# A change to a kernel

A Trainium2 kernel in raw Bass. Each change is traced through the code before it is run; then its result is given, and at the end why.

## The inputs

The reference program's inputs, by name, type and shape:

~~~text
x: float32 [16, 256, 128]
ctx_1024: float32 [16, 64, 128]
mask_BxS2_bf1: bool [16, 64]
L0_xattn_Wq: float32 [1024, 128]
L0_xattn_Wkv: float32 [2048, 128]
L0_xattn_Wout: float32 [128, 1024]
L0_xattn_b_out: float32 [128]
L0_ffn_Wqkv: float32 [6, 128, 3072]
L0_ffn_q_scale: float32 [6, 64]
L0_ffn_k_scale: float32 [6, 64]
L0_ffn_Wo: float32 [6, 1024, 128]
L0_ffn_ln_g: float32 [6, 128]
L0_ffn_ln_b: float32 [6, 128]
L0_ffn_W1: float32 [6, 128, 682]
L0_ffn_b1: float32 [6, 682]
L0_ffn_W2: float32 [6, 341, 128]
L0_ffn_b2: float32 [6, 128]
L1_xattn_projection: float32 [32, 128]
L1_ffn_clip_x: float32 [1]
L1_ffn_clip_down: float32 [1]
L1_ffn_w_gate: float32 [352, 128]
L1_ffn_w_up: float32 [352, 128]
L1_ffn_w_down: float32 [128, 352]
L2_xattn_Wk1: float32 [128, 128]
L2_xattn_Wq1: float32 [128, 128]
L2_xattn_Wv1: float32 [128, 128]
L2_xattn_Wk2: float32 [128, 128]
L2_xattn_Wq2: float32 [128, 128]
L2_xattn_Wv2: float32 [128, 128]
L2_xattn_W1: float32 [128, 128]
L2_xattn_b1: float32 [128]
L2_xattn_W2: float32 [128, 128]
L2_xattn_b2: float32 [128]
L2_xattn_gamma: float32 [128]
L2_xattn_beta: float32 [128]
L2_ffn_W_fc: float32 [512, 128]
L2_ffn_ln_w: float32 [512]
L2_ffn_ln_b: float32 [512]
L2_ffn_W_proj: float32 [128, 512]
L3_xattn_W: float32 [128, 128]
L3_xattn_b: float32 [128]
L3_ffn_Ws: float32 [128, 8]
L3_ffn_bs: float32 [8]
L3_ffn_W1: float32 [8, 128, 512]
L3_ffn_b1: float32 [8, 512]
L3_ffn_W2: float32 [8, 512, 128]
L3_ffn_b2: float32 [8, 128]
~~~

## The kernel

This version passes the check below. Parts that the changes do not touch are left out, as marked.

~~~python
from contextlib import ExitStack
import numpy as np
import concourse.bass as bass
from concourse import mybir
F32 = mybir.dt.float32
BF16 = mybir.dt.bfloat16
I32 = mybir.dt.int32
U8 = mybir.dt.uint8
ALU = mybir.AluOpType
# ... lines 10 to 15 stand in the diff
PASS_TILES = PASS_TOK // 128
PASSES = BATCH * SEQ // PASS_TOK
HEADS, HEAD_DIM = 16, 64
INNER = HEADS * HEAD_DIM
GROUP = 8
PAIRS = HEADS // 2
ROUND = 12582912.0
RSQRT_SEED = 1597463007.0
class Chain:
    def __init__(self, engine, semaphore):
        self.engine, self.semaphore, self.count = engine, semaphore, 0
    def link(self, instruction):
        instruction.then_inc(self.semaphore, 1)
        self.count += 1
        self.engine.wait_ge(self.semaphore, self.count)
    def mark(self, instruction):
        instruction.then_inc(self.semaphore, 1)
        self.count += 1
    def wait(self):
        self.engine.wait_ge(self.semaphore, self.count)
    def reset(self):
        self.engine.wait_ge(self.semaphore, self.count)
        self.engine.sem_clear(self.semaphore)
        self.count = 0
def clear(nc, semaphores):
    with nc.Block() as block:
        @block.sync
        def _(sp):
            for semaphore in semaphores:
                sp.sem_clear(semaphore)
# ... lines 46 to 50 left out
        last = vector.scalar_tensor_tensor(out, work, 1.5, out, ALU.add, ALU.mult)
# ... lines 52 to 54 left out
def alone(engine):
    engine.nop(nofuse=True)
def over(ap, shape):
    return ap.unsqueeze(len(ap.shape)).broadcast_to(shape)
def layer_norm_tiles(nc, dve, chain, source, out, work, eps=1e-5):
# ... lines 60 to 66 left out
    chain.link(nc.vector.tensor_scalar(var[:, 0, :], mv[:, :, 1], eps, None, ALU.add))
    chain.link(rsqrt(nc.vector, chain, var[:, 1, :], var[:, 0, :], var[:, 2, :]))
    for t in range(PASS_TILES):
        last = nc.vector.tensor_scalar(out(t), source(t), mv[:, t, 0:1], var[:, 1, t:t + 1], ALU.subtract, ALU.mult)
# ... lines 71 to 77 stand in the diff
    PASS_CHUNKS = 2 * PASS_TILES
    with ExitStack() as ctx:
        def sb(name, shape, dt=F32):
            return ctx.enter_context(nc.sbuf_tensor("x_" + name, shape, dt))
        used = []
        def sem(name):
            used.append(ctx.enter_context(nc.semaphore("x_" + name)))
            return used[-1]
        bank = [ctx.enter_context(nc.psum_tensor(f"x_bank{i}", [128, 512], F32)) for i in range(8)]
        score_bank, unit_bank, mix_bank, prob_bank, x_bank = bank[0:2], bank[2:4], bank[4:6], bank[6], bank[7]
        fold_bank = (bank[4], bank[5], bank[0], bank[1], bank[4], bank[5], bank[6], bank[7])
        w_q, w_k, w_v, w_out = sb("w_q", [128, PAIRS, 2, DIM]), sb("w_k", [128, PAIRS, DIM]), sb("w_v", [128, PAIRS, DIM]), sb("w_out", [128, PAIRS, 2, DIM])
        fold_q = sb("fold_q", [128, PAIRS, 2, DIM])
# ... lines 91 to 96 stand in the diff
        ones = sb("ones", [1, 128])
        ones_b = sb("ones_b", [1, 128], BF16)
        stats, mv, var = sb("stats", [128, TILES, 6]), sb("mv", [128, TILES, 2]), sb("var", [128, 3, TILES])
        xn = sb("xn", [128, 2, PASS_TOK])
        xn_t = sb("xn_t", [128, 2, PASS_TOK])
        g = sb("g", [128, 2, 2, HEADS, CTX])
        vo = sb("vo", [128, 2, 2, PAIRS, DIM])
        score = sb("score", [128, 2, GROUP, CTX])
        stat = sb("stat", [128, 2, 3, GROUP])
        prob = sb("prob", [128, 2, GROUP, CTX])
# ... lines 107 to 111 left out
        consts, zeroed, mask_made, own_v = sem("consts"), sem("zeroed"), sem("mask_made"), sem("own_vector")
        folded, fold_made, unit_done, unit_made = sem("folded"), sem("fold_made"), sem("unit_done"), sem("unit_made")
        normed, x_turned, xn_t_made = sem("normed"), sem("x_turned"), sem("xn_t_made")
# ... lines 115 to 120 stand in the diff
            return x_all[:, DIM * t:DIM * t + DIM]
        @block.sync
        def _(sp):
            def load_x(p):
                at = slice(PASS_TOK * p, PASS_TOK * p + PASS_TOK)
                sp.dma_start(x_all[:, at], dram["x"][:, at]).then_inc(x_in[p], 16)
            sp.dma_start(w_k[:, :, :], dram["x_Wk"]).then_inc(w_k_in, 16)
            for n in range(2):
                half = slice(64 * n, 64 * n + 64)
                sp.dma_start(w_q[half, :, n, :], dram["x_Wq"][half, :, :]).then_inc(w_q_in, 16)
# ... lines 131 to 133 left out
            sp.dma_start(w_v[:, :, :], dram["x_Wv"]).then_inc(w_v_in, 16)
            for n in range(2):
                half = slice(64 * n, 64 * n + 64)
                sp.dma_start(w_out[half, :, n, :], dram["x_Wout"][half, :, :]).then_inc(w_out_in, 16)
# ... lines 138 to 143 stand in the diff
            nc.gpsimd.memset(ones_b[:, :], 1.0).then_inc(consts, 1)
# ... lines 145 to 150 stand in the diff
                pe.wait_ge(normed, p + 1)
                if p == 1:
                    pe.wait_ge(fold_made, 8)
# ... lines 154 to 156 left out
            def fold(n):
                if n == 0:
                    pe.wait_ge(w_k_in, 16)
                    pe.wait_ge(w_q_in, 32)
                    pe.wait_ge(zeroed, 2)
                if n == 4:
                    pe.wait_ge(w_v_in, 16)
                    pe.wait_ge(w_out_in, 32)
                    pe.wait_ge(zeroed, 4)
                if n == 4 or n == 5:
                    pe.wait_ge(fold_made, n - 3)
                if n == 7:
                    pe.wait_ge(xn_t_made, 1)
                left, right = (w_k, w_q) if n < 4 else (w_v, w_out)
# ... lines 171 to 174 left out
            def unit(p, u):
                n = 8 * p + u
                if n >= 2:
                    pe.wait_ge(unit_made, n - 1)
                to = unit_bank[n % 2]
                if u < 4:
                    if p == 0:
                        pe.wait_ge(ctx_in, 16)
                        pe.wait_ge(fold_made, u + 1)
                    for h in range(4):
                        last = nc.tensor.matmul(to[:, 128 * h:128 * h + 128], fold_q[:, 2 * u + h // 2, h % 2, :], ctx_t[:, 2 * CTX * p:2 * CTX * p + 2 * CTX], start=True, stop=True)
                else:
                    b, q = (u - 4) // 2, u % 2
                    if p == 0:
                        pe.wait_ge(fold_made, 6 + 2 * q)
# ... lines 190 to 193 left out
            def scores(j):
                t, half = j // 2, j % 2
# ... lines 196 to 198 left out
                if t % PASS_TILES == 0:
                    pe.wait_ge(unit_made, 8 * p + 2 * half + 2)
                if j < 2:
                    pe.wait_ge(fold_made, 3 + j)
                else:
                    pe.wait_ge(lowered, j - 1)
                to = score_bank[j % 2]
                nc.tensor.matmul(to[:, :], ones_b[:, :], mask_b[:, 2 * p + b, :].unsqueeze(1).broadcast_to([1, GROUP, CTX]), start=True, stop=False)
                at = 128 * (t % PASS_TILES)
                nc.tensor.matmul(to[:, :], xn_t[:, p % 2, at:at + 128], g[:, p % 2, b, GROUP * half:GROUP * half + GROUP, :],
                                 start=False, stop=True).then_inc(scores_done, 1)
            def turn_prob(j):
# ... lines 211 to 213 left out
                else:
                    pe.wait_ge(fold_made, 7)
                for b in range(4):
                    last = nc.tensor.transpose(prob_bank[:, 128 * b:128 * b + 128], prob[:, j % 2, 2 * b:2 * b + 2, :].rearrange("p a c -> p (a c)"), ident[:, :])
                last.then_inc(prob_turned, 1)
            def mix(j):
                t, half = j // 2, j % 2
                p, batch = t // PASS_TILES, (t % PASS_TILES) // 2
                pe.wait_ge(prob_t_made, j + 1)
                pe.wait_ge(unit_made, 8 * p + 8)
                if half == 0 and t >= 2:
                    pe.wait_ge(added, t - 1)
                to = mix_bank[t % 2][:, 0:DIM]
                if half == 0:
                    nc.tensor.matmul(to, ones[:, :], b_out[:, :], start=True, stop=False)
# ... lines 229 to 234 stand in the diff
            turn_x(0)
            for u in range(4):
                unit(0, u)
            pe.wait_ge(mask_made, 3)
            for i in range(N + 3):
                p, slot = i // PASS_CHUNKS, i % PASS_CHUNKS
                if i < N:
# ... lines 242 to 250 left out
                    if slot == PASS_CHUNKS - 1:
                        turn_x(p + 1)
                if 2 <= i < N + 2:
# ... lines 254 to 259 stand in the diff
            def take_stats(p):
                dve.wait_ge(x_in[p], 16)
                for t in range(PASS_TILES * p, PASS_TILES * p + PASS_TILES):
# ... lines 263 to 277 left out
            def soften(j):
# ... lines 279 to 281 left out
                source = score_bank[j % 2][:, :].rearrange("p (h c) -> p h c", c=CTX)
                chain.link(nc.vector.tensor_reduce(stat[:, j % 2, 0, :], source, AX_X, ALU.max))
                nc.vector.tensor_tensor(score[:, j % 2, :, :], source, over(stat[:, j % 2, 0, :], [128, GROUP, CTX]), ALU.subtract).then_inc(lowered, 1)
            def weigh(j):
# ... lines 286 to 290 left out
                nc.vector.tensor_tensor(prob[:, j % 2, :, :], score[:, j % 2, :, :], over(stat[:, j % 2, 2, :], [128, GROUP, CTX]), ALU.mult).then_inc(prob_made, 1)
# ... lines 292 to 331 left out
        def _(act):
# ... lines 333 to 340 left out
            def x_copy(p):
# ... lines 342 to 344 left out
                nc.scalar.activation(xn_t[:, p % 2, :], x_bank[:, :], ACT.Copy).then_inc(xn_t_made, 1)
            def unit_copy(p, u):
# ... lines 347 to 352 left out
                else:
# ... lines 354 to 356 left out
                    at, source = vo[:, p % 2, (u - 4) // 2, 4 * q:4 * q + 4, :], source.rearrange("p (b d) -> p b d", b=4)
                nc.scalar.activation(at, source, ACT.Copy).then_inc(unit_made, 1)
            def prob_copy(j):
# ... lines 360 to 362 left out
                nc.scalar.activation(prob_t[:, j % 2, :, :], prob_bank[:, :].rearrange("p (b n) -> p b n", b=4), ACT.Copy).then_inc(prob_t_made, 1)
            def exponent(j):
                act.wait_ge(lowered, j + 1)
# ... lines 366 to 371 left out
            for i in range(N + 2):
# ... lines 373 to 381 left out
                if 1 <= i < N:
                    exponent(i)
                if p + 1 < PASSES and slot == PASS_CHUNKS - 1:
# ... lines 385 to 399 stand in the diff
    ONES_ROW = 96
    CUBIC = 0.375
    with ExitStack() as ctx:
        def sb(name, shape, dt=F32):
            return ctx.enter_context(nc.sbuf_tensor("f_" + name, shape, dt))
        used = []
        def sem(name):
            used.append(ctx.enter_context(nc.semaphore("f_" + name)))
            return used[-1]
        bank = [ctx.enter_context(nc.psum_tensor(f"f_bank{i}", [128, 512], F32)) for i in range(8)]
# ... lines 410 to 423 stand in the diff
        rot_a = sb("rot_a", [128, 4, 2, 512])
        rot_b = sb("rot_b", [128, 2, 2, 512])
        sums = sb("sums", [128, 2, 16])
# ... lines 427 to 433 stand in the diff
        prob = sb("prob", [128, 2, GROUP, 64])
        stat = sb("stat", [128, 2, 3, GROUP])
        prob_t = sb("prob_t", [128, 2, 512])
        x_shifted = sb("x_shifted", [128, PASS_TILES, DIM])
# ... lines 438 to 440 left out
        f_nt = sb("f_nt", [128, PASS_TOK])
        gate = sb("gate", [128, 3, PASS_TOK])
        wv_pair = sb("wv_pair", [128, DIM])
# ... lines 444 to 458 stand in the diff
        ln_in, w_1_in, w_2_in = sem("ln_in"), sem("w_1_in"), sem("w_2_in")
        own_v = sem("own_vector")
        x_taken = [sem(f"x_taken{s}") for s in range(2)]
        x_turned = [sem(f"x_turned{s}") for s in range(2)]
        xs_made = [sem(f"xs_made{s}") for s in range(2)]
        fold_in, fold_done, fold_made, fold_out = sem("fold_in"), sem("fold_done"), sem("fold_made"), sem("fold_out")
# ... lines 465 to 494 left out
        def x_tile(p, t):
            return x_all[:, bass.ds(((p + t // PASS_TILES) % PASSES) * PASS_TOK + DIM * (t % PASS_TILES), DIM)]
        @block.sync
        def _(sp):
            def rows(name, layer):
                return dram[name][bass.ds(layer, 1)].rearrange("a p n -> (a p) n")
            def load_qk(g, layer):
                source = dram["Wqk"][bass.ds(layer, 1)].rearrange("a p n d -> (a p) n d")
                sp.dma_start(w_qk[:, :, 512 * g:512 * g + 512], source[:, :, 512 * g:512 * g + 512]).then_inc(w_qk_in[g], 16)
            def load_vo(g, layer):
                sp.dma_start(w_vo[:, 4 * g:4 * g + 4, :, :].rearrange("p b n d -> p b (n d)"),
                             vo_dram[bass.ds(layer * PAIRS + 4 * g, 4)].rearrange("b p n -> p b n")).then_inc(w_vo_in[g], 16)
            def load_rot(half, layer):
                source = rows_of(rot_dram, layer)
                sp.dma_start(rot[:, half, :, :].rearrange("p n d -> p (n d)"), source[:, 256 * half:256 * half + 256]).then_inc(rot_in[half], 16)
            def rows_of(tensor, layer):
                return tensor[bass.ds(layer, 1)].rearrange("a p n -> (a p) n")
            def load_ln(layer):
                sp.dma_start(ln_cols[:, :], rows("cols", layer)[:, 0:2]).then_inc(ln_in, 16)
            def load_w_1(layer):
                sp.dma_start(w_1[:, :], rows("W1", layer)).then_inc(w_1_in, 16)
                sp.dma_start(cols[:, :], rows("cols", layer)[:, 2:8]).then_inc(w_1_in, 16)
            def load_w_2(layer):
                sp.dma_start(w_2[:, :, :], dram["W2"][bass.ds(layer, 1)].rearrange("a p n d -> (a p) n d")).then_inc(w_2_in, 16)
            def load_pair(p):
                at = p + PAIRS
                sp.dma_start(wv_pair[:, :], rows("Wv_t", at)).then_inc(fold_in, 16)
                for n in range(2):
                    sp.dma_start(wo_pair[64 * n:64 * n + 64, n, :], rows("Wo", at)[64 * n:64 * n + 64, :]).then_inc(fold_in, 16)
            def good_for_layer(semaphore, layer, each=16):
# ... lines 525 to 553 stand in the diff
                sp.wait_ge(vb_copied, count(p, i))
                alone(sp)
                sp.wait_ge(mixed, count(p, i - 4))
                alone(sp)
                for n in range(2):
                    r = 64 * n
                    sp.dma_start(vo_off[r + 32:r + 64, g, at:at + 2, :], vo[r:r + 32, g, at:at + 2, :]).then_inc(vo_moved[g][t % 2], 16)
                    if t % 2:
                        sp.dma_start(vo_off[r:r + 32, g, 2:4, :], vo[r + 32:r + 64, g, 1:3, :]).then_inc(vo_moved[g][t % 2], 16)
                    else:
                        sp.dma_start(vo_off[r:r + 32, g, 1, :], vo[r + 32:r + 64, g, 0, :]).then_inc(vo_moved[g][t % 2], 16)
            def shift_x(p, q):
# ... lines 566 to 569 left out
                source = x_all[:, q * PASS_TOK:(q + 1) * PASS_TOK].rearrange("p (t n) -> p t n", n=DIM)
                sp.dma_start(x_shifted[:, :, 0:64], source[:, :, 0:64]).then_inc(x_shifted_in, 16)
                sp.dma_start(x_shifted[1:128, :, 64:128], source[0:127, :, 64:128]).then_inc(x_shifted_in, 16)
                sp.dma_start(x_shifted[0:1, 1::2, 64:128], source[127:128, 0::2, 64:128]).then_inc(x_shifted_in, 16)
            def one_pass(layer, q, first=False, last=False):
                p = layer * PASSES + q
                for r in range(PASS_TILES):
# ... lines 577 to 579 left out
                    if r == 0 and q == 0 and not first:
                        sp.wait_ge(vb_done, count(p, -1))
                        alone(sp)
                        load_vo(1, layer)
# ... lines 584 to 590 left out
                    if r == 1:
                        sp.wait_ge(fold_made, p + 1)
# ... lines 593 to 616 left out
                    if q == 3 and r == 0 and not first:
                        good_for_layer(w_1_in, layer, 32)
                        good_for_layer(w_2_in, layer)
                    if q == PASSES - 1 and r == PASS_TILES - 1 and not last:
                        for g in range(2):
# ... lines 622 to 625 left out
                            load_qk(g, layer + 1)
# ... lines 627 to 630 left out
                        load_rot(0, layer + 1)
# ... lines 632 to 635 left out
                        load_vo(0, layer + 1)
            for q in range(PASSES):
                one_pass(0, q, first=True)
            with sp.Fori(1, DEPTH - 1) as layer:
                for q in range(PASSES):
                    one_pass(layer, q)
            for q in range(PASSES):
                one_pass(DEPTH - 1, q, last=True)
# ... lines 644 to 646 left out
            sp.wait_ge(fold_out, LAST * 16)
            alone(sp)
            sp.wait_ge(x_shifted_in, LAST * 48)
# ... lines 650 to 662 stand in the diff
                for t in range(2):
                    turned = nc.tensor.transpose(bank[F][:, 128 * t:128 * t + 128], xw[:, s, 128 * t:128 * t + 128], ident[:, :])
                turned.then_inc(x_turned[s], 1)
            def chunk_x(t):
                t = t % PASS_TILES
                return xs_t[:, t // 2, 128 * (t % 2):128 * (t % 2) + 128]
            def project_k(p, t, g):
                i = 2 * t + g
                pe.wait_ge(w_qk_in[g], p * 16 + 16)
# ... lines 672 to 675 left out
                nc.tensor.matmul(flat(K), chunk_x(t), w_qk[:, 1, 512 * g:512 * g + 512], start=True, stop=True).then_inc(k_done, 1)
            def project_q(p, t, g):
# ... lines 678 to 680 left out
                nc.tensor.matmul(flat(Q), chunk_x(t), w_qk[:, 0, 512 * g:512 * g + 512], start=True, stop=True).then_inc(q_done, 1)
            def values(t, g, j):
                x = chunk_x(t)[:, 64 * j:64 * j + 64]
                for w in range(4):
                    at = 32 * (w % 2)
                    done = nc.tensor.matmul(bank[V][32 * w:32 * w + 32, :], x[:, at:at + 32], w_vo[:, 4 * g:4 * g + 4, w // 2, :], start=True, stop=True)
                return done
            def values_a(p, t, g):
                pe.wait_ge(w_vo_in[g], (p + t // PASS_TILES) * 16 + 16)
# ... lines 690 to 705 left out
            def scores(p, t, g):
                pe.wait_ge(k_t_made, count(p, 2 * t + g))
                pe.wait_ge(seeded, count(p, 2 * t + g))
                for b in range(4):
                    for w in range(4):
                        at = WINDOW * (4 * (t % 2) + w)
                        done = nc.tensor.matmul(
# ... lines 713 to 723 left out
            def mix(p, t, g):
# ... lines 725 to 729 left out
                for b in range(4):
                    for w in range(4):
                        source = vo if w % 2 else vo_off
                        done = nc.tensor.matmul(
# ... lines 734 to 771 left out
            def down_proj(p):
# ... lines 773 to 776 left out
                for t in range(PASS_TILES):
                    for k, n in enumerate((128, 128, ONES_ROW + 1)):
                        done = nc.tensor.matmul(bank[F][:, 128 * t:128 * t + 128], gate[0:n, k, 128 * t:128 * t + 128], w_2[0:n, k, :],
# ... lines 780 to 782 left out
            def body(p):
                for r in range(PASS_TILES):
# ... lines 785 to 827 left out
                    if r == 0 and has(p, 0):
                        pe.wait_ge(fold_made, p + 1)
# ... lines 830 to 845 left out
                        mix(p, r - 2, 1)
            for p in range(LAST + 3):
                body(Steady(p) if 3 <= p < LAST else p)
# ... lines 849 to 869 stand in the diff
            dve.sem_inc(f_normed, 1)
            chain.reset()
            def rotate(p, t, g, n, part):
                i = 2 * t + g
                slot, half = 2 * (t % 2) + g, t % 2
                c_tab = rot[:, half, 2 * n, :].unsqueeze(1).broadcast_to([128, GROUP, HEAD_DIM])
                s_tab = rot[:, half, 2 * n + 1, :].rearrange("p (s d) -> p s d", s=2).unsqueeze(1).broadcast_to([128, GROUP, 2, 32])
                if part == 0:
                    if n == 1:
                        dve.wait_ge(rot_in[half], p * 16 + 16)
# ... lines 880 to 882 left out
                    source = flat((Q, K)[n]).rearrange("p (h d) -> p h d", h=GROUP)
                    nc.vector.tensor_tensor(rot_a[:, slot, n, :].rearrange("p (h d) -> p h d", h=GROUP), source, c_tab, ALU.mult)
                else:
                    swapped = flat((Q, K)[n]).rearrange("p (h s d) -> p h s d", h=GROUP, s=2)[:, :, ::-1, :]
                    nc.vector.tensor_tensor(rot_b[:, g, n, :].rearrange("p (h s d) -> p h s d", h=GROUP, s=2), swapped, s_tab, ALU.mult).then_inc((q_rotated, k_rotated)[n], 1)
            def length(p, t, g):
                dve.wait_ge(q_squared, count(p, 2 * t + g))
                nc.vector.tensor_reduce(sums[:, g, :], squares[:, g, :, :].rearrange("p n (h d) -> p (n h) d", h=GROUP), AX_X, ALU.add).then_inc(lengths, 1)
# ... lines 891 to 1017 left out
        def _(pool):
            for semaphore in (rot_summed, qk_normed, prob_made):
                pool.sem_inc(semaphore, AHEAD)
            def take_x(s, p):
                pool.wait_ge(x_stored, p + 1)
                pool.wait_ge(x_turned[s], p)
# ... lines 1024 to 1029 stand in the diff
                pool.wait_ge(q_rotated, count(p, 2 * t + g))
                alone(pool)
                nc.gpsimd.tensor_tensor(rot_a[:, slot, :, :], rot_a[:, slot, :, :], rot_b[:, g, :, :], ALU.add).then_inc(rot_summed, 1)
            def scale(p, t, g):
# ... lines 1034 to 1037 left out
                heads = rot_a[:, slot, :, :].rearrange("p n (h d) -> p (n h) d", h=GROUP)
                nc.gpsimd.tensor_tensor(heads, heads, over(norm[:, 16 * g:16 * g + 16], [128, 16, HEAD_DIM]), ALU.mult).then_inc(qk_normed, 1)
            def weigh(p, t, g):
# ... lines 1041 to 1043 left out
                nc.gpsimd.tensor_tensor(prob[:, g, :, :], score[:, g, :, :], over(stat[:, g, 2, :], [128, GROUP, 64]), ALU.mult).then_inc(prob_made, 1)
# ... lines 1045 to 1059 left out
                    if on(r - 1):
                        weigh(p, r - 1, 0)
                    if on(r):
                        add_up(p, r, 1)
# ... lines 1064 to 1075 stand in the diff
                act.sem_inc(semaphore, AHEAD)
            for g in range(2):
                for h in range(2):
                    act.sem_inc(vo_moved[g][h], 64)
            def shift_in(s, p):
                act.wait_ge(x_turned[s], p + 1)
                source = bank[F][:, 0:SEQ]
                nc.scalar.activation(xs_t[0:64, s, :], source[0:64, :], ACT.Copy).then_inc(xs_made[s], 1)
                nc.scalar.activation(xs_t[64:128, s, 1:SEQ], source[64:128, 0:SEQ - 1], ACT.Copy).then_inc(xs_made[s], 1)
            shift_in(0, 0)
            def square(p, t, g, n):
# ... lines 1087 to 1090 left out
                nc.scalar.activation(squares[:, g, n, :], flat((Q, K)[n]), ACT.Square).then_inc((q_squared, k_squared)[n], 1)
            def copy_values(p, t, g, j):
# ... lines 1093 to 1097 left out
                nc.scalar.activation(vo[:, g, 2 * (t % 2) + j, :], flat(V), ACT.Copy).then_inc((va_copied, vb_copied)[j], 1)
            def copy_q(p, t, g):
                act.wait_ge(q_turned, count(p, 2 * t + g))
                act.wait_ge(scores_done, count(p, 2 * t + g - 2))
                nc.scalar.activation(q_t[:, g, :], flat(T), ACT.Copy).then_inc(q_t_made, 1)
            def copy_k(p, t, g):
                act.wait_ge(k_turned, count(p, 2 * t + g))
                at = WINDOW + 128 * (t % 2)
                for n in range(2):
                    r = 64 * n
                    done = nc.scalar.activation(k_t[r:r + 64, n, 4 * g:4 * g + 4, at:at + 128], flat(T)[r:r + 64, :].rearrange("p (b n) -> p b n", b=4), ACT.Copy)
                done.then_inc(k_t_made, 1)
            def seed(p, t, g):
                act.wait_ge(shifted, count(p, 2 * t + g - 1))
                nc.scalar.activation(flat(S), band[:, t % 2, :], ACT.Copy).then_inc(seeded, 1)
            def exponential(p, t, g):
                act.wait_ge(shifted, count(p, 2 * t + g))
                nc.scalar.activation(score[:, g, :, :], score[:, g, :, :], ACT.Exp, scale=QK_SCALE * CUBIC * CUBIC).then_inc(exped, 1)
            def copy_prob(p, t, g):
                act.wait_ge(prob_turned, count(p, 2 * t + g))
                act.wait_ge(mixed, count(p, 2 * t + g - 2))
                nc.scalar.activation(prob_t[:, g, :], flat(P), ACT.Copy).then_inc(prob_t_made, 1)
# ... lines 1120 to 1189 left out
def kernel_attention_and_ffn(nc, x_all, s_all, ident, dram):
# ... lines 1191 to 1198 left out
    with ExitStack() as ctx:
        def sb(name, shape, dt=F32):
            return ctx.enter_context(nc.sbuf_tensor("k_" + name, shape, dt))
        used = []
        def sem(name):
            used.append(ctx.enter_context(nc.semaphore("k_" + name)))
            return used[-1]
        bank = [ctx.enter_context(nc.psum_tensor(f"k_bank{i}", [128, 512], F32)) for i in range(8)]
# ... lines 1207 to 1270 left out
        def _(pe):
# ... lines 1272 to 1345 left out
            for k in range(2 * K):
                to = tile(bank[k // 4], k % 4)
# ... lines 1348 to 1350 left out
            for k in range(K):
                to = tile(bank[1], 2 + k) if k < 2 else tile(bank[3], 0)
# ... lines 1353 to 1588 left out
def two_attentions(nc, x_all, ident, ident_bf, dram):
# ... lines 1590 to 1595 left out
    WK1, WQ1, WV1, WK2, WV2, WQ2, W1, W2 = range(8)
    TOK = PASSES * PASS_TOK
    BLOCKS = [(t, b) for t in range(PASS_TILES) for b in range(t % 2 + 1)]
    with ExitStack() as ctx:
        def sb(name, shape, dt=F32):
            return ctx.enter_context(nc.sbuf_tensor("a_" + name, shape, dt))
        used = []
        def sem(name):
            used.append(ctx.enter_context(nc.semaphore("a_" + name)))
            return used[-1]
        bank = [ctx.enter_context(nc.psum_tensor(f"a_bank{i}", [128, 512], F32)) for i in range(8)]
        w = sb("w", [128, 8, DIM])
        rows = sb("rows", [128, 3, DIM])
        cols = sb("cols", [128, 3])
# ... lines 1610 to 1622 left out
        prob = sb("prob", [128, 2, PASS_TILES, SEQ])
# ... lines 1624 to 1634 left out
        first_in, rest_in, causal_made, beta_made, own_v = sem("first_in"), sem("rest_in"), sem("causal_made"), sem("beta_made"), sem("own_vector")
# ... lines 1636 to 1662 left out
        def _(pe):
# ... lines 1664 to 1694 left out
            def scores(p):
# ... lines 1696 to 1701 left out
                for t in (1, 3, 0, 2):
                    size = 128 * (t % 2 + 1)
                    to = (bank[0] if t % 2 else bank[1])[:, size * (t // 2):size * (t // 2) + size]
# ... lines 1705 to 1847 left out
        def _(pool):
# ... lines 1849 to 1853 left out
            def scale_and_shift(norm, p, beta):
# ... lines 1855 to 1859 left out
                source, to = by_tile(hat[:, p % Q, :]), by_tile(n[:, p % Q, :])
# ... lines 1861 to 2147 left out
def ternary_ffn(nc, x_all, ident, dram):
# ... lines 2149 to 2152 left out
    with ExitStack() as ctx:
        def sb(name, shape, dt=F32):
            return ctx.enter_context(nc.sbuf_tensor("g_" + name, shape, dt))
        used = []
        def sem(name):
            used.append(ctx.enter_context(nc.semaphore("g_" + name)))
            return used[-1]
        bank = [ctx.enter_context(nc.psum_tensor(f"g_bank{i}", [128, 512], F32)) for i in range(8)]
# ... lines 2161 to 2193 left out
        def _(pe):
# ... lines 2195 to 2214 left out
            def turn_h(p):
                pe.wait_ge(normed_by_vector, p + 1)
                pe.wait_ge(normed_by_scalar, p + 1)
                for k in range(K):
                    if K * p + k >= 2:
                        pe.wait_ge(hn_t_made, K * p + k - 1)
                    to = bank[5 + k % 2]
# ... lines 2222 to 2341 left out
EXPERTS = 8
# ... lines 2343 to 2347 left out
def experts(nc, x_all, ident, dram, out):
    table = nc.dram_tensor("e_table", (TILES * 128, ROW), F32, kind="Internal").ap()
    chosen = nc.dram_tensor("e_chosen", (EXPERTS * CAPACITY,), I32, kind="Internal").ap()
    with ExitStack() as ctx:
        prob = ctx.enter_context(nc.sbuf_tensor("e_prob", [128, TILES * EXPERTS], F32))
# ... lines 2353 to 2366 left out
def attend_and_route(nc, x_all, ident, dram, out, prob, table, weights, w_in, x_kept, table_in, prob_in):
# ... lines 2368 to 2372 left out
    with ExitStack() as ctx:
        def sb(name, shape, dt=F32):
            return ctx.enter_context(nc.sbuf_tensor("y_" + name, shape, dt))
        used = []
        def sem(name):
            used.append(ctx.enter_context(nc.semaphore("y_" + name)))
            return used[-1]
        x_bank, r_bank, proj_bank, s_bank, st_bank, o_bank_a, o_bank_b, route_bank = (
            ctx.enter_context(nc.psum_tensor(f"y_bank{i}", [128, 512], F32)) for i in range(8))
# ... lines 2382 to 2409 left out
        def _(sp):
# ... lines 2411 to 2416 left out
            for held, name in zip(weights, ("e_W1", "e_W2", "e_b1", "e_b2")):
                flat = held[:, :] if len(held.shape) == 2 else held[:, :, :] if len(held.shape) == 3 else held[:, :, :, :]
# ... lines 2419 to 2497 left out
        def _(dve):
# ... lines 2499 to 2537 left out
            def weigh_route(p):
# ... lines 2539 to 2542 left out
                kept = prob[:, at:at + PASS_TILES * EXPERTS].rearrange("p (t n) -> p t n", n=EXPERTS)
# ... lines 2544 to 2616 left out
def choose(nc, dram, ident, prob, chosen, slots, slots_in):
# ... lines 2618 to 2620 left out
    with ExitStack() as ctx:
        def sb(name, shape, dt=F32):
            return ctx.enter_context(nc.sbuf_tensor("ec_" + name, shape, dt))
        used = []
        def sem(name):
            used.append(ctx.enter_context(nc.semaphore("ec_" + name)))
            return used[-1]
        bank = [ctx.enter_context(nc.psum_tensor(f"ec_bank{i}", [128, 512], F32)) for i in range(7)]
        ones, ones_bf, before = sb("ones", [128, 128]), sb("ones_bf", [128, 128], BF16), sb("before", [128, 128], BF16)
# ... lines 2630 to 2653 left out
        shape = [128, TILES, EXPERTS]
# ... lines 2655 to 2767 left out
def apply_experts(nc, ident, out, table, slots, weights, ready):
# ... lines 2769 to 2772 left out
    with ExitStack() as ctx:
        def sb(name, shape, dt=F32):
            return ctx.enter_context(nc.sbuf_tensor("ea_" + name, shape, dt))
        used = []
        def sem(name):
            used.append(ctx.enter_context(nc.semaphore("ea_" + name)))
            return used[-1]
# ... lines 2780 to 2852 left out
        def _(act):
            act.wait_ge(w_in, 64)
            def copy_x(e):
# ... lines 2856 to 2858 left out
                nc.scalar.activation(x_t[:, e % 2, :], t_bank[:, :], ACT.Copy).then_inc(x_t_made, 1)
# ... lines 2860 to 2870 left out
        def _(dve):
            dve.wait_ge(w_in, 64)
            for e in range(EXPERTS):
# ... lines 2874 to 2877 left out
                nc.vector.tensor_tensor(rows[:, e % 2, :, :], o_bank[e % 2][:, :].rearrange("p (c n) -> p c n", n=DIM),
                                        b2[:, DIM * e:DIM * e + DIM].unsqueeze(1).broadcast_to([128, PARTS, DIM]), ALU.add).then_inc(bias_added, 1)
# ... lines 2880 to 2883 left out
def build(nc, arrays, out):
    with ExitStack() as ctx:
        x_all = ctx.enter_context(nc.sbuf_tensor("x_all", [128, TILES * DIM], F32))
        ident = ctx.enter_context(nc.sbuf_tensor("ident", [128, 128], F32))
        ident_bf = ctx.enter_context(nc.sbuf_tensor("ident_bf", [128, 128], BF16))
        ident_cleared, ident_made = (ctx.enter_context(nc.semaphore(n)) for n in ("ident_cleared", "ident_made"))
        with nc.Block() as block:
            @block.gpsimd
            def _(pool):
                nc.gpsimd.memset(ident[:, :], 0.0).then_inc(ident_cleared, 1)
                nc.gpsimd.memset(ident_bf[:, :], 0.0).then_inc(ident_cleared, 1)
                pool.wait_ge(ident_cleared, 2)
                for m in (ident, ident_bf):
                    nc.gpsimd.affine_select(out=m[:, :], in_=m[:, :], compare_op=ALU.not_equal, fill=1.0, base=0,
# ... lines 2898 to 2905 stand in the diff
        experts(nc, x_all, ident, arrays, out)
def constants():
    half = np.arange(0, HEAD_DIM, 2, dtype=np.float32)
    inv_freq = (np.float32(1.0) / np.power(np.float32(10000.0), half / np.float32(HEAD_DIM))).astype(np.float32)
    t = np.arange(SEQ, dtype=np.float32)
    freqs = t[:, None] * inv_freq[None, :]
    base = ((half + np.float32(0.4 * HEAD_DIM)) / np.float32(1.4 * HEAD_DIM)).astype(np.float32)
    power = (t - SEQ // 2) / np.float32(16)
    scale = np.power(base[None, :], power[:, None]).astype(np.float32)
    cos, sin = np.cos(freqs), np.sin(freqs)
    rot = np.zeros((SEQ, 4, HEAD_DIM), np.float32)
    for n, s in ((0, scale), (2, np.float32(1.0) / scale)):
        rot[:, n, :] = np.concatenate([cos * s, cos * s], -1)
        rot[:, n + 1, :] = np.concatenate([-sin * s, sin * s], -1)
    rot = rot.reshape(2, 128, 4, HEAD_DIM).transpose(1, 0, 2, 3)
# ... lines 2921 to 2924 left out
    band = np.stack([np.where(k, 0.0, -1e25).astype(np.float32) for k in (first, keep)], 1)
    band = np.tile(band, (1, 1, GROUP))
# ... lines 2927 to 2929 left out
    return {"rot": np.ascontiguousarray(rot), "band": band, "counts": counts}
def lay_out(i):
# ... lines 2932 to 2947 left out
    cols = np.zeros((6, 8, 384), np.float32)
# ... lines 2949 to 2994 left out
def kernel(**inputs):
# ... lines 2996 to 2998 left out
    arrays = lay_out(inputs)
# ... lines 3000 to 3005 left out
~~~

## The check

Each version is built for the chip and then run in the instruction-level simulator with its race detector on. The run must end, and the outputs must be finite and agree with the reference within bounds. A version can fail by a data race, a semaphore race, a deadlock, NaN or inf, wrong values, a read of memory that it has not written, or a refusal by the build. The simulator fills memory that was never written with NaN and refuses most reads of bytes that still belong to an earlier tile.

## Change 1, to the kernel above

~~~diff
--- before.py
+++ after.py
@@ -10,6 +10,7 @@
 ACT = mybir.ActivationFunctionType
 AX_X = mybir.AxisListType.X
 BATCH, SEQ, DIM = 16, 256, 128
+DEPTH, WINDOW, HALF = 6, 32, 341
 CTX = 64
 TILES = BATCH * SEQ // 128
 PASS_TOK = 512
@@ -71,7 +72,8 @@
         if t < PASS_TILES - 1:
             chain.mark(last)
     return last
-def cross_attention(nc, x_all, ident, dram, s_all):
+def cross_attention(nc, x_all, ident, dram, s_all, kept):
+    w_vo_next, rot_dram, k_t = kept["w_vo"], kept["rot_dram"], kept["k_t"]
     SCALE = HEAD_DIM ** -0.5
     MASKED = 3e38
     N = 2 * TILES
@@ -91,6 +93,11 @@
         fold_v = sb("fold_v", [128, 2, PAIRS, DIM])
         b_out = sb("b_out", [1, DIM])
         ctx_t = sb("ctx_t", [128, BATCH * CTX])
+        band_in = sb("band_in", [128, 2, 512])
+        w_k_flat, w_q_flat = w_k[:, :, :].rearrange("p b n -> p (b n)"), w_q[:, :, :, :].rearrange("p b n d -> p (b n d)")
+        rot_const = w_k_flat[:, 0:512].rearrange("p (a n d) -> p a n d", a=2, n=4)
+        head_scale = w_q_flat[:, 0:DEPTH * 256].rearrange("p (l n d) -> p l n d", l=DEPTH, n=4)
+        rot_part = (w_k_flat[:, 512:1024], w_q_flat[:, 1536:2048])
         mask_in = sb("mask_in", [1, BATCH * CTX], U8)
         mask_f = sb("mask_f", [1, BATCH * CTX])
         mask_b = sb("mask_b", [1, BATCH, CTX], BF16)
@@ -115,6 +122,8 @@
         scores_done, lowered, exped = sem("scores_done"), sem("lowered"), sem("exped")
         prob_made, prob_turned, prob_t_made = sem("prob_made"), sem("prob_turned"), sem("prob_t_made")
         mixed, added = sem("mixed"), sem("added")
+        const_in, rot_made, rot_out, kept_in = sem("const_in"), sem("rot_made"), sem("rot_out"), sem("kept_in")
+        next_in, next_folded, next_made, k_t_cleared, band_made = sem("next_in"), sem("next_folded"), sem("next_made"), sem("k_t_cleared"), sem("band_made")
         ctx.callback(clear, nc, used)
         block = ctx.enter_context(nc.Block())
         def x_tile(t):
@@ -138,6 +147,28 @@
             sp.dma_start(b_out[:, :], dram["x_b"]).then_inc(b_in, 16)
             for p in range(1, PASSES):
                 load_x(p)
+            sp.wait_ge(fold_made, 4)
+            sp.dma_start(rot_const, dram["rot"]).then_inc(const_in, 16)
+            sp.dma_start(head_scale, dram["qk_scale"]).then_inc(const_in, 16)
+            sp.dma_start(band_in[:, :, :], dram["band"]).then_inc(const_in, 16)
+            sp.wait_ge(fold_made, 8)
+            sp.dma_start(w_v[:, :, :], dram["Wv_t"][0:PAIRS].rearrange("b p n -> p b n")).then_inc(next_in, 16)
+            for n in range(2):
+                half = slice(64 * n, 64 * n + 64)
+                sp.dma_start(w_out[half, :, n, :], dram["Wo"][0:PAIRS].rearrange("b p n -> p b n")[half]).then_inc(next_in, 16)
+            def first_of(name):
+                return dram[name][0:1]
+            sp.dma_start(kept["w_qk"][:, :, :], first_of("Wqk").rearrange("a p n d -> (a p) n d")).then_inc(kept_in, 16)
+            sp.dma_start(kept["ln_cols"][:, :], first_of("cols").rearrange("a p n -> (a p) n")[:, 0:2]).then_inc(kept_in, 16)
+            sp.dma_start(kept["w_1"][:, :], first_of("W1").rearrange("a p n -> (a p) n")).then_inc(kept_in, 16)
+            sp.dma_start(kept["cols"][:, :], first_of("cols").rearrange("a p n -> (a p) n")[:, 2:8]).then_inc(kept_in, 16)
+            sp.dma_start(kept["w_2"][:, :, :], first_of("W2").rearrange("a p n d -> (a p) n d")).then_inc(kept_in, 16)
+            for layer in range(DEPTH):
+                sp.wait_ge(rot_made, layer + 1)
+                sp.dma_start(rot_dram[layer], rot_part[layer % 2]).then_inc(rot_out, 16)
+            sp.wait_ge(rot_out, 16 * DEPTH)
+            sp.dma_start(kept["rot"][:, :, :, :].rearrange("p a n d -> p (a n d)"), rot_dram[0]).then_inc(kept_in, 16)
+            sp.wait_ge(kept_in, 96)
         @block.gpsimd
         def _(pool):
             nc.gpsimd.memset(ones[:, :], 1.0).then_inc(consts, 1)
@@ -145,6 +176,19 @@
             for w in (w_q, w_out):
                 nc.gpsimd.memset(w[0:64, :, 1, :], 0.0).then_inc(zeroed, 1)
                 nc.gpsimd.memset(w[64:128, :, 0, :], 0.0).then_inc(zeroed, 1)
+            pool.wait_ge(zeroed, 4)
+            nc.gpsimd.memset(k_t[:, :, :, :], 0.0).then_inc(k_t_cleared, 1)
+            pool.wait_ge(k_t_cleared, 1)
+            pool.wait_ge(const_in, 48)
+            nc.gpsimd.tensor_copy(kept["band"][:, :, :], band_in[:, :, :]).then_inc(band_made, 1)
+            pool.wait_ge(band_made, 1)
+            for layer in range(DEPTH):
+                if layer > 0:
+                    pool.wait_ge(rot_made, layer)
+                if layer >= 2:
+                    pool.wait_ge(rot_out, 16 * (layer - 1))
+                nc.gpsimd.tensor_tensor(rot_part[layer % 2].rearrange("p (a n d) -> p a n d", a=2, n=4), rot_const,
+                                        head_scale[:, layer].unsqueeze(1).broadcast_to([128, 2, 4, 64]), ALU.mult).then_inc(rot_made, 1)
         @block.tensor
         def _(pe):
             def turn_x(p):
@@ -229,6 +273,17 @@
                 for b in range(4):
                     last = nc.tensor.matmul(to, prob_t[:, j % 2, b, :], vo[:, p % 2, batch, 4 * half + b, :], start=False, stop=(half == 1 and b == 3))
                 last.then_inc(mixed, 1)
+            def fold_next(b):
+                if b == 0:
+                    pe.wait_ge(next_in, 48)
+                if b < 2:
+                    pe.wait_ge(unit_made, 8 * PASSES)
+                else:
+                    pe.wait_ge(lowered, N - 3 + b)
+                to = (unit_bank + score_bank)[b]
+                for k in range(2):
+                    last = nc.tensor.matmul(to[:, 256 * k:256 * k + 256], w_v[:, 2 * b + k, :], w_out[:, 2 * b + k, :, :], start=True, stop=True)
+                last.then_inc(next_folded, 1)
             pe.wait_ge(consts, 2)
             for n in range(4):
                 fold(n)
@@ -254,6 +309,9 @@
                     turn_prob(i - 2)
                 if i >= 3:
                     mix(i - 3)
+                if N <= i < N + 2:
+                    fold_next(2 * (i - N))
+                    fold_next(2 * (i - N) + 1)
         @block.vector
         def _(dve):
             chain = Chain(dve, own_v)
@@ -385,15 +443,18 @@
                     x_copy(p + 1)
                 if i >= 2:
                     prob_copy(i - 2)
+                if i >= N:
+                    for b in (2 * (i - N), 2 * (i - N) + 1):
+                        act.wait_ge(next_folded, b + 1)
+                        nc.scalar.activation(w_vo_next[:, 2 * b:2 * b + 2, :, :].rearrange("p b n d -> p (b n d)"), (unit_bank + score_bank)[b][:, :], ACT.Copy).then_inc(next_made, 1)
 class Steady(int):
     def __add__(self, n):
         return Steady(int(self) + n)
     def __sub__(self, n):
         return Steady(int(self) - n)
-def shifted_layers(nc, x_all, ident, ident_bf, dram):
-    DEPTH, WINDOW, QK_SCALE = 6, 32, 8.0
+def shifted_layers(nc, x_all, ident, ident_bf, dram, kept):
+    QK_SCALE = 8.0
     LAST = DEPTH * PASSES
-    HALF = 341
     CHUNKS = PASS_TILES * 2
     AHEAD = 4
     FF = [(0, 128), (128, 128), (256, 85)]
@@ -410,14 +471,8 @@
         Q, K, V, T, S, P, Y, F = range(8)
         def flat(i):
             return bank[i][:, :]
-        w_qk = sb("w_qk", [128, 2, INNER])
-        w_vo = sb("w_vo", [128, PAIRS, 2, DIM])
-        w_1 = sb("w_1", [128, 2 * HALF])
-        w_2 = sb("w_2", [128, 3, DIM])
-        ln_cols = sb("ln_cols", [128, 2])
-        cols = sb("cols", [128, 6])
-        rot = sb("rot", [128, 2, 4, HEAD_DIM])
-        band = sb("band", [128, 2, 512], BF16)
+        w_qk, w_vo, w_1, w_2, ln_cols, cols, rot, band, k_t, rot_dram = (
+            kept[n] for n in ("w_qk", "w_vo", "w_1", "w_2", "ln_cols", "cols", "rot", "band", "k_t", "rot_dram"))
         xw = sb("xw", [128, 2, SEQ])
         xs_t = sb("xs_t", [128, 2, SEQ])
         squares = sb("squares", [128, 2, 2, 512])
@@ -427,7 +482,6 @@
         norm = sb("norm", [128, 32 + PASS_TILES])
         norm_y = sb("norm_y", [128, 4, 32 + PASS_TILES])
         q_t = sb("q_t", [128, 2, 512])
-        k_t = sb("k_t", [128, 2, PAIRS, WINDOW + SEQ])
         vo = sb("vo", [128, 2, 4, 512])
         vo_off = sb("vo_off", [128, 2, 4, 512])
         score = sb("score", [128, 2, GROUP, 64])
@@ -444,15 +498,7 @@
         wo_pair = sb("wo_pair", [128, 2, DIM])
         vo_pair = sb("vo_pair", [128, 2, DIM])
         vo_dram = nc.dram_tensor("f_vo_dram", (PAIRS * (DEPTH + 1), 128, 2 * DIM), F32, kind="Internal").ap()
-        rot_dram = nc.dram_tensor("f_rot_dram", (DEPTH, 128, 2 * 4 * HEAD_DIM), F32, kind="Internal").ap()
-        band_in = prob[:, :, :, :].rearrange("p a h c -> p a (h c)")
-        rot_const = q_t[:, :, :].rearrange("p a n -> p (a n)")[:, 0:512].rearrange("p (a n d) -> p a n d", a=2, n=4)
-        head_scale = rot_a[:, :, :, :].rearrange("p a b n -> p (a b n)")[:, 0:DEPTH * 256].rearrange("p (l n d) -> p l n d", l=DEPTH, n=4)
-        rot_all = vo[:, :, :, :].rearrange("p a b n -> p (a b n)")[:, 0:DEPTH * 512].rearrange("p (l a n d) -> p l a n d", l=DEPTH, a=2, n=4)
-        wv_first = squares[:, :, :, :].rearrange("p a b n -> p (a b n)")[:, 0:PAIRS * DIM].rearrange("p (b n) -> p b n", b=PAIRS)
-        wo_first = rot_b[:, :, :, :].rearrange("p a b n -> p (a b n)").rearrange("p (b n d) -> p b n d", b=PAIRS, n=2)
-        zeroed, const_in, rot_made, rot_out = sem("zeroed"), sem("const_in"), sem("rot_made"), sem("rot_out")
-        first_in, first_folded = sem("first_in"), sem("first_folded")
+        zeroed, off_zeroed = sem("zeroed"), sem("off_zeroed")
         w_qk_in = [sem(f"w_qk_in{g}") for g in range(2)]
         w_vo_in = [sem(f"w_vo_in{g}") for g in range(2)]
         rot_in = [sem(f"rot_in{h}") for h in range(2)]
@@ -525,29 +571,12 @@
                 sp.wait_ge(semaphore, layer * (PASSES * each) + each)
                 alone(sp)
                 sp.sem_inc(semaphore, (PASSES - 1) * each)
-            sp.dma_start(rot_const, dram["rot"]).then_inc(const_in, 16)
-            sp.dma_start(head_scale, dram["qk_scale"]).then_inc(const_in, 16)
-            sp.dma_start(band_in, dram["band"]).then_inc(const_in, 16)
-            sp.dma_start(wv_first, dram["Wv_t"][0:PAIRS].rearrange("b p n -> p b n")).then_inc(first_in, 16)
-            load_qk(0, 0)
-            load_qk(1, 0)
-            load_ln(0)
-            load_w_1(0)
-            load_w_2(0)
-            sp.wait_ge(zeroed, 1)
-            for n in range(2):
-                sp.dma_start(wo_first[64 * n:64 * n + 64, :, n, :],
-                             dram["Wo"][0:PAIRS].rearrange("b p n -> p b n")[64 * n:64 * n + 64]).then_inc(first_in, 16)
             sp.wait_ge(zeroed, 2)
             load_pair(0)
-            sp.wait_ge(rot_made, DEPTH)
-            sp.dma_start(rot_dram.rearrange("l p n -> p l n"), rot_all.rearrange("p l a n d -> p l (a n d)")).then_inc(rot_out, 16)
-            sp.wait_ge(rot_out, 16)
-            load_rot(0, 0)
-            load_rot(1, 0)
-            for semaphore in (w_qk_in[0], w_qk_in[1], ln_in, w_2_in, rot_in[0], rot_in[1]):
-                good_for_layer(semaphore, 0)
-            good_for_layer(w_1_in, 0, 32)
+            for semaphore in (w_qk_in[0], w_qk_in[1], w_vo_in[0], w_vo_in[1], ln_in, w_2_in, rot_in[0], rot_in[1]):
+                sp.sem_inc(semaphore, PASSES * 16)
+            sp.sem_inc(w_1_in, PASSES * 32)
+            sp.wait_ge(off_zeroed, 2)
             def shift_values(p, t, g):
                 i = 2 * t + g
                 at = 2 * (t % 2)
@@ -650,13 +679,6 @@
             alone(sp)
         @block.tensor
         def _(pe):
-            pe.wait_ge(first_in, 48)
-            for b in range(PAIRS):
-                done = nc.tensor.matmul(bank[b // 2][:, 256 * (b % 2):256 * (b % 2) + 256], wv_first[:, b, :],
-                                        wo_first[:, b, :, :], start=True, stop=True)
-                if b % 2:
-                    done.then_inc(first_folded, 1)
-            pe.wait_ge(zeroed, 2)
             nc.tensor.matmul(flat(S), ident_bf[:, :], band[:, 0, :], start=True, stop=True).then_inc(s_opened, 1)
             def turn_x(s, p):
                 pe.wait_ge(x_taken[s], p + 1)
@@ -849,21 +871,11 @@
         @block.vector
         def _(dve):
             chain = Chain(dve, own_v)
-            nc.vector.memset(wo_first, 0.0).then_inc(zeroed, 1)
-            chain.mark(nc.vector.memset(xs_t[:, :, :], 0.0))
+            nc.vector.memset(xs_t[:, :, :], 0.0).then_inc(zeroed, 1)
+            nc.vector.memset(wo_pair[:, :, :], 0.0).then_inc(zeroed, 1)
             chain.mark(nc.vector.memset(gate[:, :, :], 0.0))
-            chain.mark(nc.vector.memset(wo_pair[:, :, :], 0.0))
-            chain.mark(nc.vector.memset(k_t[:, :, :, :], 0.0))
-            chain.mark(nc.vector.memset(vo_off[:, :, :, :], 0.0))
-            chain.mark(nc.vector.memset(x_shifted[:, :, :], 0.0))
             chain.wait()
             chain.mark(nc.vector.memset(gate[ONES_ROW:ONES_ROW + 1, 2, :], 1.0))
-            dve.wait_ge(const_in, 48)
-            chain.link(nc.vector.tensor_copy(band[:, :, :], band_in))
-            nc.vector.nop().then_inc(zeroed, 1)
-            for layer in range(DEPTH):
-                nc.vector.tensor_tensor(rot_all[:, layer], rot_const, head_scale[:, layer].unsqueeze(1).broadcast_to([128, 2, 4, HEAD_DIM]), ALU.mult).then_inc(rot_made, 1)
-            dve.wait_ge(rot_made, DEPTH)
             for semaphore in (q_rotated, k_rotated, lengths, shifted, inverted, added, norms_made):
                 dve.sem_inc(semaphore, AHEAD)
             dve.sem_inc(x_stored, PASSES)
@@ -1024,6 +1036,11 @@
                 alone(pool)
                 nc.gpsimd.tensor_copy(xw[:, s, :], x_all[:, bass.ds((p % PASSES) * PASS_TOK + SEQ * s, SEQ)]).then_inc(x_taken[s], 1)
             nc.gpsimd.tensor_copy(xw[:, 0, :], x_all[:, 0:SEQ]).then_inc(x_taken[0], 1)
+            pool.wait_ge(x_taken[0], 1)
+            nc.gpsimd.memset(vo_off[:, :, :, :], 0.0).then_inc(off_zeroed, 1)
+            pool.wait_ge(off_zeroed, 1)
+            nc.gpsimd.memset(x_shifted[:, :, :], 0.0).then_inc(off_zeroed, 1)
+            pool.wait_ge(off_zeroed, 2)
             def add_up(p, t, g):
                 slot = 2 * (t % 2) + g
                 pool.wait_ge(k_rotated, count(p, 2 * t + g))
@@ -1064,12 +1081,8 @@
             stream(pool, body)
         @block.scalar
         def _(act):
-            for b in range(4):
-                act.wait_ge(first_folded, b + 1)
-                nc.scalar.activation(w_vo[:, 2 * b:2 * b + 2, :, :].rearrange("p b n d -> p (b n d)"), flat(b), ACT.Copy).then_inc(w_vo_in[b // 2], PASSES * 8)
             act.wait_ge(zeroed, 2)
             act.wait_ge(s_opened, 1)
-            act.wait_ge(rot_out, 16)
             for semaphore in (q_squared, k_squared, va_copied, vb_copied, q_t_made, k_t_made, exped, prob_t_made):
                 act.sem_inc(semaphore, AHEAD)
             for semaphore in (seeded, scores_done, q_turned, k_turned, q_done, k_done, va_done, vb_done, prob_turned, mixed):
@@ -2898,8 +2911,14 @@
                                             pattern=[[-1, 128]], channel_multiplier=1).then_inc(ident_made, 1)
                 pool.wait_ge(ident_made, 2)
         with nc.sbuf_tensor("s_all", [128, TILES * DIM], F32) as s_all:
-            cross_attention(nc, x_all, ident, arrays, s_all)
-            shifted_layers(nc, s_all, ident, ident_bf, arrays)
+            with ExitStack() as layers:
+                kept = {n: layers.enter_context(nc.sbuf_tensor("f_" + n, shape, dt)) for n, shape, dt in (
+                    ("w_qk", [128, 2, INNER], F32), ("w_vo", [128, PAIRS, 2, DIM], F32), ("w_1", [128, 2 * HALF], F32), ("w_2", [128, 3, DIM], F32),
+                    ("ln_cols", [128, 2], F32), ("cols", [128, 6], F32), ("rot", [128, 2, 4, HEAD_DIM], F32), ("band", [128, 2, 512], BF16),
+                    ("k_t", [128, 2, PAIRS, WINDOW + SEQ], F32))}
+                kept["rot_dram"] = nc.dram_tensor("f_rot_dram", (DEPTH, 128, 2 * 4 * HEAD_DIM), F32, kind="Internal").ap()
+                cross_attention(nc, x_all, ident, arrays, s_all, kept)
+                shifted_layers(nc, s_all, ident, ident_bf, arrays, kept)
             kernel_attention_and_ffn(nc, x_all, s_all, ident, arrays)
         two_attentions(nc, x_all, ident, ident_bf, arrays)
         ternary_ffn(nc, x_all, ident, arrays)
~~~

### Trace

1. The diff, hunk by hunk.
 - Module constants: `DEPTH, WINDOW, HALF` move to the top.
 - `cross_attention` takes `kept` and names `w_vo_next`, `rot_dram`, `k_t`.
 - New SBUF: `band_in`. New views: `rot_const` and `rot_part[0]` in `w_k`, `head_scale` and `rot_part[1]` in `w_q`.
 - New semaphores: const_in, rot_made, rot_out, kept_in, next_in, next_folded, next_made, k_t_cleared, band_made.
 - SP: loads constants, next weights and the kept tensors, and stores six rotary tables.
 - Pool: clears `k_t`, copies `band`, makes six tables.
 - PE: `fold_next` into `unit_bank` and `score_bank`. ACT copies them to `w_vo_next`.
 - `shifted_layers`: tensors come from `kept`, the setup is removed, `off_zeroed` is new, `zeroed` is re-counted, and SP raises the load semaphores.
 - `build`: allocates `kept` around both calls.

2. Space, with `kept` now live during cross attention. `kept` in bytes: 8192 + 8192 + 2728 + 1536 + 8 + 24 + 2048 + 2048 + 18432 = 43208. `x_all`, `s_all` and the identities take 33536. The printed cross tensors, with the left-out part limited to lines 107 to 111, come to about 112 KB. That is near 189 KB against the roughly 208 KiB (212992 bytes) the Trainium skill (SBUF page) gives as usable. About 23 KB remain for the unseen declarations, so no refusal is visible.

3. Are the aliases of `w_k` and `w_q` free when overwritten? Folds 0 to 3 read them (`left, right = (w_k, w_q) if n < 4`). SP waits `fold_made, 4` before the constant loads. `rot_const` is columns 0..511 of 1024 and `rot_part[0]` is 512..1023. `head_scale` is 6*256 = 1536 columns and `rot_part[1]` is 1536..2047. The regions are disjoint. Pool waits `const_in, 48`, the full total of three DMAs, before reading them and before its first write. The copies that raise `fold_made` are left out. The count of 4 covers the four `w_k` folds by the same numbering that `unit` uses with `fold_made, u + 1`.

4. Are `w_v` and `w_out` free? SP waits `fold_made, 8`, then issues one load of `w_v` and two of `w_out`, 48 in all. `fold_next(0)` waits `next_in, 48`. The off-diagonal halves of `w_out` were zeroed by Pool and the loads write only the diagonal halves, so the zeros hold.

5. `fold_next` banks. N = 64 and PASSES = 8. At i = 64, b = 0 and 1 wait `unit_made, 64`, which is every unit copy. At i = 65, b = 2 waits `lowered, 63`: the last user of `score_bank[0]` is j = 62. b = 3 waits `lowered, 64`, for j = 63. Each output is 256 fp32 columns, two to a bank. Four banks times two pairs covers 8 pairs, the same order as the removed setup.

6. Could ACT and PE block each other here? ACT at i = 64 does `prob_copy(62)` before waiting `next_folded`. PE at i = 64 does `turn_prob(62)` and `mix(61)`, then folds. `mix(61)` needs `prob_t_made` 62, made at ACT i = 63. At i = 65, `mix(62)` needs 63, made before ACT's first new wait. No cycle appears.

7. The rotary loop, by hand. Pool:
 - layer 0 writes `rot_part[0]`, rot_made 1.
 - layer 1 waits rot_made 1, writes `rot_part[1]`, rot_made 2.
 - layer 2 waits rot_made 2, then `pool.wait_ge(rot_out, 16 * (layer - 1))`, that is 16, and overwrites `rot_part[0]`.

 SP: `sp.wait_ge(rot_made, layer + 1)`, then `sp.dma_start(rot_dram[layer], rot_part[layer % 2]).then_inc(rot_out, 16)`. There is no wait on `rot_out` inside this loop.

8. Can DMA 1 be in flight while Pool waits for 16? DMA 0 is issued after rot_made 1 and DMA 1 after rot_made 2. Pool reaches its rot_out wait also after rot_made 2. Nothing makes DMA 1 wait for DMA 0 or for Pool's wait. Both add 16 to the same semaphore, so 16 may be eight engine increments from each, or all sixteen of DMA 1. The Trainium skill (DMA page) says two DMAs in flight sharing one semaphore can pass such a wait before the earlier has landed, that completion is not FIFO per issuing engine, and asks for one semaphore per in-flight slot. Both transfers sit on SP's queue, but that does not close the question.

9. Later trips: layer 3 waits 32 while DMA 2 can be in flight after rot_made 3, and the same at 48 for layer 4 and 64 for layer 5. The consequence is an overwrite of `rot_part[layer % 2]` while DMA layer - 2 may still read it. The final `rot_out` wait of 96 is a full total and is sound, but it comes after Pool's writes. The old code stored all tables with one DMA and waited 16, which had no such ambiguity.

10. `kept_in`: w_qk, ln_cols, w_1, cols, w_2 and rot are six DMAs, 96, waited as a full total. The load of `kept["rot"]` follows `rot_out` 96. `next_made` has no waiter, but its writes are read only in the next block.

11. Pool legality: `memset`, `tensor_copy` and `tensor_tensor` touch SBUF only. `band` is converted from fp32 to bf16, and the copy follows `const_in` 48.

12. `shifted_layers` counts. The old ACT copies gave `w_vo_in[g]` twice PASSES*8 = 128, and now SP adds PASSES*16 = 128. `w_1_in` gets 256, matching one 32 plus seven more. `zeroed` reaches 2 after `xs_t` and `wo_pair`. ACT waits 2 before writing `xs_t`, and SP waits 2 before `load_pair(0)` writes `wo_pair`.

13. `vo_off` and `x_shifted` are now cleared by Pool. SP waits `off_zeroed, 2` before it can issue `shift_values` or `shift_x`. Mix's own waits are left out. `k_t` and `band` are cleared or filled in the previous block under the same `kept` names, and the gate memsets stay in the DVE chain, closed by `chain.reset()`.

14. Weighing: space, the folds, the aliases and the re-counted semaphores hold on the printed lines. The fault that stands is the intermediate wait on `rot_out`, which two unordered DMA increments can meet, from layer 2 onward. The resulting overwrite of `rot_part` is its consequence, so a semaphore race is the likely first report, ahead of a plain data race. The remaining doubt is whether the detector treats increments from one queue as ordered.

Verdict before the run: it fails with a semaphore race (chance of passing: 22 in 100).

### Result

The version failed with a semaphore race.

~~~text
SemaphoreRace: Pool (I-141) waits for semaphore $138 x_rot_out >= 16, which can be met by SP (I-108) (incremented it to 16) and also by SP (I-110) (incremented it to 32): on hardware the wait may pass after either.
~~~

## Trying a fix

Steps 7 to 9 found it: Pool's `x_rot_out >= 16`, at layer 2, can be met by I-108 or I-110, the stores of layers 0 and 1. Each `rot_part` slot needs its own completion count; this still lets the two stores overlap.

~~~diff
--- before.py
+++ after.py
@@ -123,5 +123,6 @@
         prob_made, prob_turned, prob_t_made = sem("prob_made"), sem("prob_turned"), sem("prob_t_made")
         mixed, added = sem("mixed"), sem("added")
-        const_in, rot_made, rot_out, kept_in = sem("const_in"), sem("rot_made"), sem("rot_out"), sem("kept_in")
+        const_in, rot_made, kept_in = sem("const_in"), sem("rot_made"), sem("kept_in")
+        rot_out = [sem(f"rot_out{s}") for s in range(2)]
         next_in, next_folded, next_made, k_t_cleared, band_made = sem("next_in"), sem("next_folded"), sem("next_made"), sem("k_t_cleared"), sem("band_made")
         ctx.callback(clear, nc, used)
@@ -166,6 +167,7 @@
             for layer in range(DEPTH):
                 sp.wait_ge(rot_made, layer + 1)
-                sp.dma_start(rot_dram[layer], rot_part[layer % 2]).then_inc(rot_out, 16)
-            sp.wait_ge(rot_out, 16 * DEPTH)
+                sp.dma_start(rot_dram[layer], rot_part[layer % 2]).then_inc(rot_out[layer % 2], 16)
+            for s in range(2):
+                sp.wait_ge(rot_out[s], 8 * DEPTH)
             sp.dma_start(kept["rot"][:, :, :, :].rearrange("p a n d -> p (a n d)"), rot_dram[0]).then_inc(kept_in, 16)
             sp.wait_ge(kept_in, 96)
@@ -187,5 +189,5 @@
                     pool.wait_ge(rot_made, layer)
                 if layer >= 2:
-                    pool.wait_ge(rot_out, 16 * (layer - 1))
+                    pool.wait_ge(rot_out[layer % 2], 16 * (layer // 2))
                 nc.gpsimd.tensor_tensor(rot_part[layer % 2].rearrange("p (a n d) -> p a n d", a=2, n=4), rot_const,
                                         head_scale[:, layer].unsqueeze(1).broadcast_to([128, 2, 4, 64]), ALU.mult).then_inc(rot_made, 1)
~~~

Layers 2 and 3 wait for 16 on their slot, 4 and 5 for 32. The next store on a slot needs the `rot_made` increment that follows Pool's wait, so no uncounted increment can meet it. Three stores per slot give 48, which is `8 * DEPTH`. One more semaphore is used. The main risk is a fault hidden so far in `shifted_layers`, whose setup order changed and whose waits are partly left out. Chance of passing: 80 in 100.

The patched version passed the check.

The simulator run confirms that one semaphore per `rot_part` slot removes the race; the patched version was not run on a chip. The patch cures the fault and leaves the two stores free to overlap. It gives up nothing of the change and costs one more semaphore. A wait of SP on `rot_out` before each next store would be another place to mend, at the price of that overlap. The risk that the forecast placed in `shifted_layers` did not show.

## Why change 1 failed

The rule comes from the Trainium skill's DMA page: where a wait counts only the earlier one's increments, DMAs in flight need one semaphore per slot, because the increments of a later DMA can fill that wait. Before the change, one store carried all tables and its full 16 was awaited.

A chip could be harmed (not run). With 128 partitions each store spans 16 engines; if eight finish both stores, the count is 16 while the others may still be reading `rot_part[0]`, which Pool then overwrites.

The trace in hindsight. The trace's forecast was right. Step 8 decided it, with step 7's trace of the waits.

Two statements are false. Step 8 says 16 may be "all sixteen of DMA 1". On the skill's DMA page an engine's increment lands after its earlier writes, so store 0's increment from that engine comes first. The mixed case of eight from each stands. Step 2 says the printed cross tensors "come to about 112 KB". They sum to 108,352 bytes, giving 185,096 in all and leaving about 27,700 of about 212,800.

The result settles step 14's doubt: the detector did not take the increments of these two stores, both issued by SP, as ordered. Steps 2, 3 and 13 rested partly on left-out lines; the build of the patched version closes step 2, and its run closes steps 3 and 13 only for the simulator.

To carry over. When one DMA is split into several over a double buffer, check each intermediate wait on their shared semaphore: if the next DMA's increments are ordered neither after that wait nor after the increments that it counts, give each buffer slot its own semaphore, or make the issuer wait for the earlier DMA first.
